# Row norm and first hidden unit of the five message-passing layers, rescheduled across the scalar, tensor and vector engines

A Trainium2 kernel in raw Bass, reviewed for correctness before it was run.

## The reference

~~~python
import numpy as np
import jax
import jax.numpy as jnp
def _softmax(x, axis=-1):
    return jax.nn.softmax(x, axis=axis)
def _gelu(x):
    return jax.nn.gelu(x, approximate=True)
def _silu(x):
    return jax.nn.silu(x)
def _sigmoid(x):
    return jax.nn.sigmoid(x)
def _layernorm(x, axis=-1, eps=1e-05):
    m = jnp.mean(x, axis=axis, keepdims=True)
    v = jnp.var(x, axis=axis, keepdims=True)
    return (x - m) / jnp.sqrt(v + eps)
def _scatter_add(tgt, idx, src, axis=0):
    return tgt.at[idx].add(src)
def _segment_sum(src, seg, n):
    return jax.ops.segment_sum(src, seg, n)
kernel_name = 'mk_gnn_preln_d4_gnn_r32_7c934a'
def setup_inputs(seed: int=0):
    np.random.seed(seed)
    _w = jnp.asarray
    def _rec_inputs():
        import jax
        import jax.numpy as jnp
        _gk = jax.random.key(seed)
        x = -0.000202 + 1 * jax.random.normal(jax.random.fold_in(_gk, 1), (3125, 64), jnp.float32)
        _s = jax.random.randint(jax.random.fold_in(_gk, 2), (25000,), 0, 3125, jnp.int32)
        _d = jax.random.randint(jax.random.fold_in(_gk, 3), (25000,), 0, 3125, jnp.int32)
        _loop = jnp.arange(3125, dtype=jnp.int32)
        src = jnp.concatenate([_s, _d, _loop])
        dst = jnp.concatenate([_d, _s, _loop])
        _o = jnp.argsort(dst, stable=True)
        src = src[_o]
        dst = dst[_o]
        edge_attr_32 = 0.000196303 + 1.00016 * jax.random.normal(jax.random.fold_in(_gk, 12), (53125, 32), jnp.float32)
        return (x, src, dst, edge_attr_32)
    x, src, dst, edge_attr_32 = _rec_inputs()
    def _L0_gnn_setup():
        import jax, jax.numpy as jnp
        import numpy as np
        N_NODES = 3125
        N_EDGES = 50000
        D = 64
        def _sage_layer(h, src, dst, W_self, W_neigh, b, n_nodes):
            msg = h[src]
            agg = jax.ops.segment_sum(msg, dst, num_segments=n_nodes)
            deg = jax.ops.segment_sum(jnp.ones((src.shape[0], 1), h.dtype), dst, num_segments=n_nodes)
            h_neigh = agg / jnp.maximum(deg, 1.0)
            return h @ W_self + h_neigh @ W_neigh + b
        key = jax.random.key(seed)
        ks = jax.random.split(key, 9)
        x = jax.random.normal(ks[0], (N_NODES, D), dtype=jnp.float32)
        src = jax.random.randint(ks[1], (N_EDGES,), 0, N_NODES, dtype=jnp.int64)
        dst = jax.random.randint(ks[2], (N_EDGES,), 0, N_NODES, dtype=jnp.int64)
        s = 1.0 / np.sqrt(D)
        W_self1 = jax.random.normal(ks[3], (D, D), dtype=jnp.float32) * s
        W_neigh1 = jax.random.normal(ks[4], (D, D), dtype=jnp.float32) * s
        b1 = jnp.zeros((D,), dtype=jnp.float32)
        W_self2 = jax.random.normal(ks[5], (D, D), dtype=jnp.float32) * s
        W_neigh2 = jax.random.normal(ks[6], (D, D), dtype=jnp.float32) * s
        b2 = jnp.zeros((D,), dtype=jnp.float32)
        return {'x': x, 'src': src, 'dst': dst, 'W_self1': W_self1, 'W_neigh1': W_neigh1, 'b1': b1, 'W_self2': W_self2, 'W_neigh2': W_neigh2, 'b2': b2}
    _L0_gnn_all = _L0_gnn_setup()
    _L0_gnn_in = {k: v for k, v in _L0_gnn_all.items() if k in ('W_self1', 'W_neigh1', 'b1', 'W_self2', 'W_neigh2', 'b2')}
    del _L0_gnn_all
    def _L1_gnn_setup():
        import jax, jax.numpy as jnp
        import numpy as np
        N_NODES = 3125
        N_EDGES = 50000
        D_IN = 64
        D_HID = 64
        key = jax.random.key(seed)
        k_x, k_e, k_wl, k_wr, k_b = jax.random.split(key, 5)
        x = jax.random.normal(k_x, (N_NODES, D_IN), dtype=jnp.float32)
        edge_index = jax.random.randint(k_e, (2, N_EDGES), 0, N_NODES, dtype=jnp.int64)
        scale = 1.0 / np.sqrt(D_IN)
        W_l = jax.random.uniform(k_wl, (D_IN, D_HID), jnp.float32, -scale, scale)
        W_r = jax.random.uniform(k_wr, (D_IN, D_HID), jnp.float32, -scale, scale)
        b = jax.random.uniform(k_b, (D_HID,), jnp.float32, -scale, scale)
        return {'x': x, 'edge_index': edge_index, 'W_l': W_l, 'W_r': W_r, 'b': b}
    _L1_gnn_all = _L1_gnn_setup()
    _L1_gnn_in = {k: v for k, v in _L1_gnn_all.items() if k in ('W_l', 'W_r', 'b')}
    del _L1_gnn_all
    def _L2_gnn_setup():
        import jax, jax.numpy as jnp
        import numpy as np
        EPS = 0.001
        def _cheb_edge_weights(edge_index, n_nodes):
            row, col = (edge_index[0], edge_index[1])
            mask = (row != col).astype(jnp.float32)
            deg = jax.ops.segment_sum(mask, row, num_segments=n_nodes)
            dinv = jnp.where(deg > 0, jax.lax.rsqrt(jnp.maximum(deg, 1.0)), 0.0)
            return -dinv[row] * dinv[col] * mask
        def _instance_norm(x, gamma, beta):
            m = jnp.mean(x)
            v = jnp.mean(jnp.square(x - m))
            return (x - m) * jax.lax.rsqrt(v + EPS) * gamma + beta
        key = jax.random.key(seed)
        ks = jax.random.split(key, 4)
        N, E, C, D = (50000, 25000, 64, 3)
        x = jax.random.normal(ks[0], (N, C), jnp.float32)
        edge_index = jax.random.randint(ks[1], (2, E), 0, N, jnp.int32)
        W0 = jax.random.normal(ks[2], (D, C, C), jnp.float32) * 0.05
        W1 = jax.random.normal(ks[3], (D, C, C), jnp.float32) * 0.05
        b = jnp.zeros((D, C), jnp.float32)
        gamma = jnp.ones((D,), jnp.float32)
        beta = jnp.zeros((D,), jnp.float32)
        return {'x': x, 'edge_index': edge_index, 'W0': W0, 'W1': W1, 'b': b, 'gamma': gamma, 'beta': beta}
    _L2_gnn_all = _L2_gnn_setup()
    _L2_gnn_in = {k: v for k, v in _L2_gnn_all.items() if k in ('W0', 'W1', 'b', 'gamma', 'beta')}
    del _L2_gnn_all
    def _L3_gnn_setup():
        import jax, jax.numpy as jnp
        import numpy as np
        N, D, E, ED, L = (3125, 64, 25000, 32, 5)
        LN_EPS = 1e-05
        def _leaky(x):
            return jax.nn.leaky_relu(x, negative_slope=0.1)
        key = jax.random.key(seed)
        ks = jax.random.split(key, 16)
        s = 0.05
        return {'x': jax.random.normal(ks[0], (N, D), dtype=jnp.float32), 'edge_index': jax.random.randint(ks[1], (2, E), 0, N, dtype=jnp.int64), 'edge_attr': jax.random.normal(ks[2], (E, ED), dtype=jnp.float32), 'W1': jax.random.normal(ks[3], (L, D, 2 * D), dtype=jnp.float32) * s, 'b1': jnp.zeros((L, 2 * D), dtype=jnp.float32), 'W2': jax.random.normal(ks[4], (L, 2 * D, D), dtype=jnp.float32) * s, 'b2': jnp.zeros((L, D), dtype=jnp.float32), 'We1': jax.random.normal(ks[5], (L, ED, D), dtype=jnp.float32) * s, 'be1': jnp.zeros((L, D), dtype=jnp.float32), 'We2': jax.random.normal(ks[6], (L, D, D), dtype=jnp.float32) * s, 'be2': jnp.zeros((L, D), dtype=jnp.float32), 'res_w': jnp.ones((L,), dtype=jnp.float32), 'dot_scale': jnp.ones((L,), dtype=jnp.float32), 'ln_g': jnp.ones((L, D), dtype=jnp.float32), 'ln_b': jnp.zeros((L, D), dtype=jnp.float32)}
    _L3_gnn_all = _L3_gnn_setup()
    _L3_gnn_in = {k: v for k, v in _L3_gnn_all.items() if k in ('W1', 'b1', 'W2', 'b2', 'We1', 'be1', 'We2', 'be2', 'res_w', 'dot_scale', 'ln_g', 'ln_b')}
    del _L3_gnn_all
    return {'x': x, 'src': src, 'dst': dst, 'edge_attr_32': edge_attr_32, 'L0_gnn_W_self1': _L0_gnn_in['W_self1'], 'L0_gnn_W_neigh1': _L0_gnn_in['W_neigh1'], 'L0_gnn_b1': _L0_gnn_in['b1'], 'L0_gnn_W_self2': _L0_gnn_in['W_self2'], 'L0_gnn_W_neigh2': _L0_gnn_in['W_neigh2'], 'L0_gnn_b2': _L0_gnn_in['b2'], 'L1_gnn_W_l': _L1_gnn_in['W_l'], 'L1_gnn_W_r': _L1_gnn_in['W_r'], 'L1_gnn_b': _L1_gnn_in['b'], 'L2_gnn_W0': _L2_gnn_in['W0'], 'L2_gnn_W1': _L2_gnn_in['W1'], 'L2_gnn_b': _L2_gnn_in['b'], 'L2_gnn_gamma': _L2_gnn_in['gamma'], 'L2_gnn_beta': _L2_gnn_in['beta'], 'L3_gnn_W1': _L3_gnn_in['W1'], 'L3_gnn_b1': _L3_gnn_in['b1'], 'L3_gnn_W2': _L3_gnn_in['W2'], 'L3_gnn_b2': _L3_gnn_in['b2'], 'L3_gnn_We1': _L3_gnn_in['We1'], 'L3_gnn_be1': _L3_gnn_in['be1'], 'L3_gnn_We2': _L3_gnn_in['We2'], 'L3_gnn_be2': _L3_gnn_in['be2'], 'L3_gnn_res_w': _L3_gnn_in['res_w'], 'L3_gnn_dot_scale': _L3_gnn_in['dot_scale'], 'L3_gnn_ln_g': _L3_gnn_in['ln_g'], 'L3_gnn_ln_b': _L3_gnn_in['ln_b']}
def reference(x, src, dst, edge_attr_32, L0_gnn_W_self1, L0_gnn_W_neigh1, L0_gnn_b1, L0_gnn_W_self2, L0_gnn_W_neigh2, L0_gnn_b2, L1_gnn_W_l, L1_gnn_W_r, L1_gnn_b, L2_gnn_W0, L2_gnn_W1, L2_gnn_b, L2_gnn_gamma, L2_gnn_beta, L3_gnn_W1, L3_gnn_b1, L3_gnn_W2, L3_gnn_b2, L3_gnn_We1, L3_gnn_be1, L3_gnn_We2, L3_gnn_be2, L3_gnn_res_w, L3_gnn_dot_scale, L3_gnn_ln_g, L3_gnn_ln_b):
    import jax
    import jax.numpy as jnp
    def _L0_gnn_ref(x, src, dst, W_self1, W_neigh1, b1, W_self2, W_neigh2, b2):
        import jax, jax.numpy as jnp
        import numpy as np
        N_NODES = 3125
        N_EDGES = 50000
        D = 64
        def _sage_layer(h, src, dst, W_self, W_neigh, b, n_nodes):
            msg = h[src]
            agg = jax.ops.segment_sum(msg, dst, num_segments=n_nodes)
            deg = jax.ops.segment_sum(jnp.ones((src.shape[0], 1), h.dtype), dst, num_segments=n_nodes)
            h_neigh = agg / jnp.maximum(deg, 1.0)
            return h @ W_self + h_neigh @ W_neigh + b
        n = x.shape[0]
        h = _sage_layer(x, src, dst, W_self1, W_neigh1, b1, n)
        h = _sage_layer(h, src, dst, W_self2, W_neigh2, b2, n)
        return h
    def _L1_gnn_ref(x, edge_index, W_l, W_r, b):
        import jax, jax.numpy as jnp
        import numpy as np
        N_NODES = 3125
        N_EDGES = 50000
        D_IN = 64
        D_HID = 64
        src = edge_index[0]
        dst = edge_index[1]
        n = x.shape[0]
        msg = x[src]
        s = jax.ops.segment_sum(msg, dst, num_segments=n)
        cnt = jax.ops.segment_sum(jnp.ones((src.shape[0],), x.dtype), dst, num_segments=n)
        agg = s / jnp.maximum(cnt, 1.0)[:, None]
        out = agg @ W_l + x @ W_r + b
        return jax.nn.relu(out)
    def _L2_gnn_ref(x, edge_index, W0, W1, b, gamma, beta):
        import jax, jax.numpy as jnp
        import numpy as np
        EPS = 0.001
        def _cheb_edge_weights(edge_index, n_nodes):
            row, col = (edge_index[0], edge_index[1])
            mask = (row != col).astype(jnp.float32)
            deg = jax.ops.segment_sum(mask, row, num_segments=n_nodes)
            dinv = jnp.where(deg > 0, jax.lax.rsqrt(jnp.maximum(deg, 1.0)), 0.0)
            return -dinv[row] * dinv[col] * mask
        def _instance_norm(x, gamma, beta):
            m = jnp.mean(x)
            v = jnp.mean(jnp.square(x - m))
            return (x - m) * jax.lax.rsqrt(v + EPS) * gamma + beta
        n = x.shape[0]
        row, col = (edge_index[0], edge_index[1])
        w = _cheb_edge_weights(edge_index, n)
        depth = W0.shape[0]
        x1 = None
        for i in range(depth):
            Tx1 = jax.ops.segment_sum(w[:, None] * x[row], col, num_segments=n)
            x = x @ W0[i].T + Tx1 @ W1[i].T + b[i]
            x = _instance_norm(x, gamma[i], beta[i])
            if i == 0:
                x1 = x
            elif i < depth - 1:
                x = jax.nn.relu(x)
        return jax.nn.relu((x + x1) / 2)
    def _L3_gnn_ref(x, edge_index, edge_attr, W1, b1, W2, b2, We1, be1, We2, be2, res_w, dot_scale, ln_g, ln_b):
        import jax, jax.numpy as jnp
        import numpy as np
        N, D, E, ED, L = (3125, 64, 25000, 32, 5)
        LN_EPS = 1e-05
        def _leaky(x):
            return jax.nn.leaky_relu(x, negative_slope=0.1)
        src, dst = (edge_index[0], edge_index[1])
        n = x.shape[0]
        for l in range(W1.shape[0]):
            h = _leaky(x @ W1[l] + b1[l]) @ W2[l] + b2[l]
            e = _leaky(edge_attr @ We1[l] + be1[l]) @ We2[l] + be2[l]
            msg = h[src] * e * dot_scale[l]
            agg = jax.ops.segment_sum(msg, dst, num_segments=n)
            out = x + agg * res_w[l]
            mu = jnp.mean(out, axis=-1, keepdims=True)
            var = jnp.mean(jnp.square(out - mu), axis=-1, keepdims=True)
            x = (out - mu) * jax.lax.rsqrt(var + LN_EPS) * ln_g[l] + ln_b[l]
        return x
    edge_index = jnp.stack([src, dst])
    h = jnp.maximum(_layernorm(x, axis=-1), 0.0)
    x = x + _L0_gnn_ref(h, src, dst, L0_gnn_W_self1, L0_gnn_W_neigh1, L0_gnn_b1, L0_gnn_W_self2, L0_gnn_W_neigh2, L0_gnn_b2)
    h = jnp.maximum(_layernorm(x, axis=-1), 0.0)
    x = x + _L1_gnn_ref(h, edge_index, L1_gnn_W_l, L1_gnn_W_r, L1_gnn_b)
    h = jnp.maximum(_layernorm(x, axis=-1), 0.0)
    x = x + _L2_gnn_ref(h, edge_index, L2_gnn_W0, L2_gnn_W1, L2_gnn_b, L2_gnn_gamma, L2_gnn_beta)
    h = jnp.maximum(_layernorm(x, axis=-1), 0.0)
    x = x + _L3_gnn_ref(h, edge_index, edge_attr_32, L3_gnn_W1, L3_gnn_b1, L3_gnn_W2, L3_gnn_b2, L3_gnn_We1, L3_gnn_be1, L3_gnn_We2, L3_gnn_be2, L3_gnn_res_w, L3_gnn_dot_scale, L3_gnn_ln_g, L3_gnn_ln_b)
    return x
_drawn_inputs = setup_inputs
def setup_inputs(seed=0):
    import zlib
    import numpy as np
    out = dict(_drawn_inputs(seed))
    spreads = {'L0_gnn_b1': (0.0, 0.1),
     'L0_gnn_b2': (0.0, 0.1),
     'L2_gnn_b': (0.0, 0.1),
     'L2_gnn_gamma': (1.0, 0.2),
     'L2_gnn_beta': (0.0, 0.355),
     'L3_gnn_b1': (0.0, 0.1),
     'L3_gnn_b2': (0.0, 0.1),
     'L3_gnn_be1': (0.0, 0.1),
     'L3_gnn_be2': (0.0, 0.1),
     'L3_gnn_res_w': (1.0, 0.2),
     'L3_gnn_dot_scale': (1.0, 0.2),
     'L3_gnn_ln_g': (1.0, 0.2),
     'L3_gnn_ln_b': (0.0, 0.1)}
    factors = {}
    for name, (base, spread) in spreads.items():
        noise = np.random.default_rng([zlib.crc32(name.encode()), seed]).standard_normal(out[name].shape)
        drawn = base * np.exp(spread * noise) if base else spread * noise
        out[name] = jnp.asarray(drawn.astype(out[name].dtype))
    for name, factor in factors.items():
        out[name] = (out[name] * factor).astype(out[name].dtype)
    return out
~~~

## The kernel before

This version passed the check below.

Parts that the change does not touch are left out, as marked.

~~~python
import concourse.bass as bass
from concourse import mybir
from contextlib import ExitStack
NODES, D, EDGES, ED, LAYERS = 3125, 64, 53125, 32, 5
P = 128
NB = -(-NODES // P)
NPAD = NB * P
TILES = -(-EDGES // P)
EPAD = TILES * P
QUAD = 4
QUADS = TILES // QUAD
SLOTS = 4
ROUNDS = QUADS // SLOTS
BANK = 512
STAGES = 2 + 1 + 3 + LAYERS
LAST_BLOCK = NODES - (NB - 1) * P
ROWS = TILES // 4
PAIRS = (NB + 1) // 2
MASKS = 2 * PAIRS
DENSE = STAGES - LAYERS
SPAN = 12
KEYS = NB * SPAN
ACOLS = NODES + SPAN - 1
PW = 3 * D + 2
OUTS = 8
HALF = (NB + 1) // 2
HALVES = (slice(0, HALF), slice(HALF, NB))
CHUNKS = ((0, 8), (8, 16), (16, NB))
COUNTED = 6
EARLY = 16
UNITS = -(-NB // QUAD)
ZEROED = 5
SHARE = 8
assert TILES % (QUAD * SLOTS) == 0
def gnn_program(nc, x, src_t, dst_t, dst_r, attr_t, w_self1, w_neigh1, b_1, w_self2, w_neigh2, b_2,
# ... lines 36 to 38 left out
    ALU, ACT, AX = mybir.AluOpType, mybir.ActivationFunctionType, mybir.AxisListType
    ctx = ExitStack()
    with ctx:
        def sb(name, shape, dt=f32):
            return ctx.enter_context(nc.sbuf_tensor(name, shape, dt))
        def sem(name):
            return ctx.enter_context(nc.semaphore(name))
# ... lines 46 to 50 left out
        table = nc.dram_tensor("table", (NPAD, D), f32, kind="Internal").ap()
        saved_tables = nc.dram_tensor("saved_tables", (P, 5 * TILES), f32, kind="Internal").ap()
        tile_range = nc.dram_tensor("tile_range", (2, TILES), f32, kind="Internal").ap()
# ... lines 54 to 84 left out
        XT = carve([P, NPAD])
# ... lines 86 to 89 left out
        H = carve([P, NB, D])
# ... lines 91 to 101 left out
        RW = carve([P, LAYERS])
        DS = carve([P, LAYERS])
        LGT = carve([P, LAYERS])
        LBT = carve([P, LAYERS])
        LG = carve([P, LAYERS, D])
        LB = carve([P, LAYERS, D])
# ... lines 108 to 140 left out
        X = sb("X", [P, NB, D])
# ... lines 142 to 177 left out
        agg_ps = ctx.enter_context(nc.psum_tensor("agg_ps", [P, 4 * BANK], f32))
        z_ps = ctx.enter_context(nc.psum_tensor("z_ps", [P, 2, BANK], f32))
        e_ps = ctx.enter_context(nc.psum_tensor("e_ps", [P, 2, BANK], f32))
# ... lines 181 to 251 left out
        NQ = -(-NB // QUAD)
# ... lines 253 to 280 left out
        ALL_IN = 16 * (len(weights) + len(nodes))
        block = ctx.enter_context(nc.Block())
        def wait(eng, semaphore, value):
            if not isinstance(value, int) or value > 0:
                eng.wait_ge(semaphore, value)
# ... lines 286 to 298 left out
        def _(sp):
            for to, of in edge_ends:
                sp.dma_start(to, of).then_inc(edges_in, 16)
            sp.wait_ge(consts, 1)
            for to, of in nodes:
                sp.dma_start(to, of).then_inc(loaded, 16)
            sp.wait_ge(dve, 6)
            sp.dma_start(tile_range[0].rearrange("(p g) -> p g", g=4), low_r).then_inc(range_out, 16)
# ... lines 307 to 310 left out
            for to, of in weights:
                sp.dma_start(to, of).then_inc(loaded, 16)
            def program(wide):
                edge_tables = tables.rearrange("p k t -> p (k t)")
# ... lines 315 to 319 left out
                for to, of in late_weights:
                    sp.dma_start(to, of).then_inc(late, 16)
                if wide == 1:
                    sp.wait_ge(late, 16 * (len(late_weights) + 1))
                skipped = DENSE if wide == 1 else 0
                def load_round(s, i):
                    l = s - DENSE + skipped
                    for j in range(SLOTS):
                        wait(sp, gathered[j], i * (16 * QUAD) + 16 * QUAD * ROUNDS * s)
                        sp.dma_start(idx_slot[:, j * QUAD:(j + 1) * QUAD],
                                     idx_all[:, bass.ds((i * SLOTS + j) * QUAD, QUAD)]).then_inc(idx_in[j], 16)
                        if l >= 0:
                            wait(sp, z_ready, i * SLOTS + (QUADS * l + j - SLOTS + 1))
                            sp.dma_start(attr[:, j, :], attr_t[:, bass.ds((i * SLOTS + j) * (QUAD * P), QUAD * P)])\
                              .then_inc(attr_in[j], 16)
# ... lines 335 to 353 left out
        def _(pool):
# ... lines 355 to 378 left out
            def program(wide):
                if wide == 1:
                    ring = SLOTS * QUAD
                    def lows(i):
                        wait(pool, low_ready, i * (ring - ring // SHARE))
                        nc.gpsimd.tensor_copy(low_slot[:, :], src_low[:, bass.ds(i * ring, ring)]).then_inc(low_in, 1)
                        pool.wait_ge(low_in, i + 1)
                        for j in range(ring):
                            if j % SHARE == SHARE - 1:
                                continue
                            if j % OUTS == 0:
                                wait(pool, counted, i * ring + (j - ring + OUTS))
                                pool.sem_inc(lows_seen, 1)
                            nc.gpsimd.tensor_scalar(hot_low[:, j, :], iota_low[:, :],
# ... lines 393 to 396 left out
                    pool.wait_ge(nb_ready, 3 * NQ)
                    for of, at in diagonals:
                        nc.gpsimd.tensor_tensor(at, at, of, ALU.add).then_inc(loops_off, 1)
                for s in range(STAGES - (DENSE if wide == 1 else 0)):
                    pool.wait_ge(table_in, 32 * (s + 1))
                    def gathers(i):
                        for j in range(SLOTS):
                            wait(pool, masked_ready, i * (SLOTS * wide) + wide * (QUADS * s + j - SLOTS + 1))
                            pool.wait_ge(idx_in[j], i * 16 + 16 * (ROUNDS * s + 1))
                            pool.sem_inc(idx_seen, 1)
# ... lines 407 to 415 left out
        def _(act):
            def program(wide):
                def copy_turned(k):
                    for g in range(NQ):
                        b0, n = dims(g)
                        act.wait_ge(turned, NQ * k + g + 1)
                        nc.scalar.activation(XT[:, b0 * P:(b0 + n) * P], z_ps[:, g % 2, 0:n * P], ACT.Copy)\
                          .then_inc(xt_ready, 1)
                roots = [0]
                def root(eps, cols, row):
                    act.wait_ge(root_in, roots[0] + 1)
                    roots[0] += 1
                    t = stat[:, row, 0:cols]
                    nc.scalar.activation(t, t, ACT.Sqrt, bias=eps[:, :]).then_inc(rooted, 1)
                if wide == 1:
                    dense_blocks()
                else:
                    root(zero_bias, NB, 6)
                    root(eps5, NB, 1)
                    copy_turned(0)
                    copy_turned(1)
                    root(eps5, NB, 1)
                    copy_turned(2)
                    root(eps5, NB, 1)
                    for i in range(3):
                        copy_turned(3 + i)
                        act.wait_ge(root_in, roots[0] + 1)
                        roots[0] += 1
                        nc.scalar.activation(part[:, 4:5], part[:, 4:5], ACT.Sqrt, bias=eps3[:, :]).then_inc(rooted, 1)
                def copy_rows(l, k):
                    _, n = dims(2 * k)
                    high = P if n > 1 else D
                    to, of = XT[0:high, k * BANK:k * BANK + n * P], z_ps[0:high, k % 2, 0:n * P]
                    act.wait_ge(rows_turned, (UNITS + 1) // 2 * l + k + 1)
                    if l == 0:
                        nc.scalar.activation(to, of, ACT.Copy).then_inc(rows_copied, 1)
                    else:
                        nc.scalar.activation(to, of, ACT.Identity, bias=LBT[0:high, l - 1:l],
                                             scale=LGT[0:high, l - 1:l]).then_inc(rows_copied, 1)
                def norm_rows(k):
                    def square(c):
                        b0, b1 = CHUNKS[c]
                        act.wait_ge(square_in, len(CHUNKS) * k + c + 1)
                        nc.scalar.activation(cat[:, b0:b1, 0:D], cat[:, b0:b1, D:2 * D], ACT.Square).then_inc(squared, 1)
                    def root_of(c):
                        b0, b1 = CHUNKS[c]
                        act.wait_ge(power_in, len(CHUNKS) * k + c + 1)
                        nc.scalar.activation(stat[:, 1, b0:b1], stat[:, 1, b0:b1], ACT.Sqrt, bias=eps5[:, :],
                                             scale=1.0 / D).then_inc(power_rooted, 1)
                    square(0)
                    square(1)
                    root_of(0)
                    square(2)
                    root_of(1)
                    if k < LAYERS:
                        copy_rows(k, 0)
                    root_of(2)
                for l in range(LAYERS):
                    norm_rows(l)
                    for u in range(UNITS):
                        _, n = dims(u)
                        if u % 2 == 0 and u:
                            copy_rows(l, u // 2)
                        act.wait_ge(hid_ps_ready, UNITS * l + u + 1)
                        wait(act, hid_ready, UNITS * l + u - 1)
                        nc.scalar.activation(hid_z[:, u % 2, 0:n * P], e_ps[:, u % 2, 0:n * P], ACT.Identity,
                                             bias=B1[:, l:l + 1]).then_inc(hid_z_ready, 1)
                    def activate(i):
                        for j in range(SLOTS):
                            act.wait_ge(z_ready, i * SLOTS + (QUADS * l + j + 1))
                            wait(act, e_ready, i * SLOTS + (QUADS * l + j - 1))
                            nc.scalar.activation(act_e[:, j % 2, :], z_ps[:, j % 2, :], ACT.Relu,
                                                 bias=BE1[:, l:l + 1]).then_inc(acted, 1)
                    rounds(act, activate, l == 0)
                norm_rows(LAYERS)
            zero_bias = zero
            def zero_block(c):
                nc.scalar.activation(adj[:, c, :].bitcast(f32), zero[:, 0:1].to_broadcast([P, ACOLS // 2]), ACT.Copy)\
                  .then_inc(adj_zero, 1)
            act.wait_ge(consts, 12)
            for c in early_zero:
                zero_block(c)
            def dense_blocks():
                for c in late_zero[ZEROED:]:
                    if c * ACOLS < 10 * TILES:
                        act.wait_ge(kept, 16)
                    zero_block(c)
                def copy_counts(i):
                    for j in range(SLOTS):
                        act.wait_ge(counted, i * SLOTS + (j + 1))
                        wait(act, added, i * SLOTS + (j - SLOTS + 1))
                        nc.scalar.activation(counts[:, j, :], agg_ps[:, j * BANK:j * BANK + KEYS], ACT.Copy)                          .then_inc(counts_ready, 1)
                rounds(act, copy_counts, True, TILES // SLOTS)
                taken_roots = [0]
                def root(t, eps):
                    taken_roots[0] += 1
                    act.wait_ge(dense_root_in, taken_roots[0])
                    nc.scalar.activation(t, t, ACT.Sqrt, bias=eps[:, :]).then_inc(dense_rooted, 1)
                def copy_cat(s, g):
                    _, n = dims(g)
                    act.wait_ge(cat_turned, NQ * s + g + 1)
                    wait(act, cat_out, NQ * s + max(0, g - 1))
                    nc.scalar.activation(turned_rows[:, g % 2, 0:n * P], z_ps[:, g % 2, 0:n * P], ACT.Copy)                      .then_inc(cat_copied, 1)
                splits = [0]
                def split(scaled):
                    first = splits[0] * 6
                    splits[0] += 1
                    for k in range(3):
                        for h, b in enumerate(HALVES):
                            act.wait_ge(rest_in, first + 2 * k + h + 1)
                            of = cat[:, b, D:2 * D] if scaled or k else cat[:, b, 0:D]
                            nc.scalar.activation(parts[:, b, k * D:(k + 1) * D], of, ACT.Copy)\
                              .then_inc(parts_ready if k == 2 else cast, 1)
                root(stat[:, 1, :], eps5)
                split(False)
                for s in range(DENSE):
                    for it in range(1, NQ + 2):
                        if s == 2 and it == COUNTED:
                            root(stat[:, 6, :], zero)
                        if it <= NQ:
                            copy_cat(s, it - 1)
                        if s in (1, 2) and it >= 2 and it != NQ:
                            root(stat[:, 1, 0:dims(it - 2)[1] + (QUAD if it > NQ else 0)], eps5)
                    if s >= 3:
                        root(part[:, 4:5], eps3)
                    if s < DENSE - 1:
                        split(s >= 2)
            branch(act, program)
        @block.tensor
        def _(pe):
            def program(wide):
# ... lines 547 to 557 left out
                def count_edges(i):
                    ring = SLOTS * QUAD
                    for j in range(ring):
# ... lines 561 to 564 left out
                        pe.wait_ge(key_ready, i * ring + (j + 1))
                        wait(pe, counts_ready, i * ring + (j - SLOTS + 1))
                        nc.tensor.matmul(agg_ps[:, j % SLOTS * BANK:j % SLOTS * BANK + KEYS], hot_low[:, j, :],
                                         hot_key[:, j % 4, :], start=True, stop=True).then_inc(counted, 1)
                def dense_stage(s):
                    for g in range(NQ + 2):
                        if g < NQ:
                            b0, n = dims(g)
                            wait(pe, nb_taken, s * NQ + max(0, g - 1))
                            for b in range(n):
                                lo = (b0 + b) * P
                                m = min(P, ACOLS - lo)
                                for c in range(NB):
                                    if g == 0 and b == 0 and c in (0, HALF):
                                        pe.wait_ge(parts_ready, s * 2 + (1 if c == 0 else 2))
                                    at = g % 2 * 2 * BANK + b * (BANK // 2)
# ... lines 581 to 583 left out
                        if 1 <= g <= NQ:
                            b0, n = dims(g - 1)
                            pe.wait_ge(cat_ready, s * NQ + g)
                            wait(pe, cat_copied, s * NQ + max(0, g - 2))
                            for b in range(n):
                                last = nc.tensor.transpose(z_ps[:, (g - 1) % 2, b * P:(b + 1) * P], cat[:, b0 + b, :],
                                                           ident[:, :])
                            last.then_inc(cat_turned, 1)
                        if g >= 2:
                            _, n = dims(g - 2)
                            pe.wait_ge(cat_copied, s * NQ + (g - 1))
                            wait(pe, cat_taken, s * NQ + max(0, g - 3))
                            for b in range(n):
                                last = nc.tensor.matmul(e_ps[:, g % 2, b * D:(b + 1) * D],
                                                        turned_rows[:, g % 2, b * P:(b + 1) * P], weight_of(s),
                                                        start=True, stop=True)
# ... lines 600 to 607 left out
                def turn(k, rows_of, width):
                    pe.wait_ge(node_in, k + 1)
                    for g in range(NQ):
                        b0, n = dims(g)
                        if g >= 2:
                            pe.wait_ge(xt_ready, NQ * k + g - 1)
# ... lines 614 to 635 left out
                def windows(i):
                    if wide > 1:
                        return None
                    _, at = nc.values_load_multi_w_load_instructions(
                        window_at[0:1, bass.ds(i * SLOTS * QUAD, SLOTS * QUAD)], engines=[pe.engine],
                        min_val=0, max_val=4 * BANK - 2 * D, bass_reorder=False,
                        skip_runtime_bounds_check_because="it comes from a block, and no block lies further")
                    return at
                def project(k, lhs, weight, ready):
                    for g in range(NQ):
                        b0, n = dims(g)
                        ready(g)
                        for b in range(n):
# ... lines 649 to 677 left out
                for l in range(LAYERS):
                    s = s0 + l
                    def turn_rows(k):
                        wait(pe, rows_copied, (UNITS + 1) // 2 * l + k - 1)
                        pe.wait_ge(rows_in, len(CHUNKS) * l + min(k + 1, len(CHUNKS)))
                        for b in range(8 * k, min(8 * k + 8, NB), 2):
                            width = min(2, NB - b) * D
                            last = nc.tensor.transpose(z_ps[0:width, k % 2, (b // 2 - 4 * k) * P:(b // 2 - 4 * k + 1) * P],
                                                       rows_buf[:, b * D:b * D + width], ident[:, :])
                        last.then_inc(rows_turned, 1)
                    def hidden(u):
                        _, n = dims(u)
                        k, high = u // 2, (P if n > 1 else D)
                        pe.wait_ge(rows_copied, (UNITS + 1) // 2 * l + k + 1)
                        if u >= 2:
                            pe.wait_ge(hid_z_ready, UNITS * l + u - 1)
                        nc.tensor.matmul(e_ps[:, u % 2, 0:n * P], W1[0:high, l, u % 2, :],
                                         XT[0:high, k * BANK:k * BANK + n * P], start=True, stop=True)\
                          .then_inc(hid_ps_ready, 1)
                    def rows_out(u):
                        _, n = dims(u)
                        pe.wait_ge(hid_ready, UNITS * l + u + 1)
                        for k in range(n):
                            b = 8 * (u // 2) + u % 2 + 2 * k
                            last = nc.tensor.matmul(agg_ps[:, b * D:(b + 1) * D], hid[:, u % QUAD, k * P:(k + 1) * P],
                                                    W2[:, l, :], start=True, stop=True)
                        if u % 2 == 1 or u == UNITS - 1:
                            last.then_inc(rows_projected, 1)
                    turn_rows(0)
                    if l == 0:
                        pe.wait_ge(hidden_weights_ready, 1)
                    for u in range(UNITS):
                        if u % 2 == 0 and u + 2 < UNITS + 1:
                            turn_rows(u // 2 + 1)
                        hidden(u)
                        if u >= 2:
                            rows_out(u - 2)
                    rows_out(UNITS - 2)
                    rows_out(UNITS - 1)
                    base = QUADS * l
                    pe.wait_ge(cleared, s0 * 2 + l + 1)
                    def first_product(i, j):
                        i, j = i + j // SLOTS, j % SLOTS
                        pe.wait_ge(attr_in[j], 16 * (ROUNDS * l + i + 1))
                        wait(pe, acted, i * SLOTS + (base + j - 1))
                        nc.tensor.matmul(z_ps[:, j % 2, :], WE1[:, l, :, :], attr[:, j, :], start=True, stop=True)\
                          .then_inc(z_ready, 1)
                    def second_product(i, j):
                        i, j = i + j // SLOTS, j % SLOTS
                        pe.wait_ge(acted, i * SLOTS + (base + j + 1))
                        wait(pe, msg_ready, i * (SLOTS * wide) + wide * (base + j - 1))
                        nc.tensor.matmul(e_ps[:, j % 2, :], pick[:, :], bc(BE2s[:, l, :], 1, 2 * QUAD),
                                         start=True, stop=False, skip_group_check=True)
                        for k in range(QUAD):
                            last = nc.tensor.matmul(e_ps[:, j % 2, k * 2 * D:(k + 1) * 2 * D],
                                                    act_e[:, j % 2, k * P:(k + 1) * P], WE2[:, l, :, :],
                                                    start=False, stop=True, skip_group_check=True)
                        last.then_inc(e_ready, 1)
                    first_product(0, 0)
                    first_product(0, 1)
                    second_product(0, 0)
                    def products(i):
# ... lines 740 to 754 left out
        def _(v):
# ... lines 756 to 760 left out
            V = nc.vector
# ... lines 762 to 765 left out
            link(V.tensor_copy(dstr_f[:, :, :], dstr_i[:, :, :]))
            link(V.tensor_reduce(low_r[:, :], dstr_f[:, :, :], AX.X, ALU.min))
            link(V.tensor_reduce(high_r[:, :], dstr_f[:, :, :], AX.X, ALU.max))
            for i_t, f_t, lo, hi in ((src_i, src_f, src_lo, src_hi), (dst_i, dst_f, dst_lo, dst_hi)):
                link(V.tensor_copy(f_t[:, :], i_t[:, :]))
# ... lines 771 to 797 left out
            link(V.tensor_scalar(window_f[:, :], cmp[:, :], float(SPAN), None, ALU.is_ge))
            link(V.tensor_reduce(spread[:, 0:1], window_f[:, :], AX.X, ALU.max))
            link(V.tensor_scalar(window_f[:, :], cmp[:, :], 1.0, None, ALU.is_lt))
            link(V.tensor_reduce(spread[:, 1:2], window_f[:, :], AX.X, ALU.max))
            link(V.tensor_tensor(window_f[:, 0:TILES - 1], last_node[:, 0:TILES - 1], first_node[:, 1:TILES], ALU.is_gt))
            link(V.tensor_reduce(spread[:, 2:3], window_f[:, 0:TILES - 1], AX.X, ALU.max))
            link(V.tensor_reduce(spread[:, 3:4], spread[:, 0:3], AX.X, ALU.max))
            v.wait_ge(consts, 17)
            v.wait_ge(adj_zero, len(early_zero))
            V.tensor_copy(spread_i[:, :], spread[:, 3:4]).then_inc(flag_ready, 1)
            began = steps[0]
            def program(wide):
# ... lines 810 to 845 left out
                def gathered_degrees():
                    for w in range(2 * wide):
                        link(V.tensor_scalar(masks[:, :, w], dst_hi[:, :], float(w), None, ALU.is_equal))
                    def hist(i):
                        for j in range(2):
                            wait(v, hist_done, i * 2 + (j - 1))
                            t = bass.ds((i * 2 + j) * QUAD, QUAD)
                            for hot, lo in ((onehot, dst_lo), (onehot_src, src_lo)):
# ... lines 854 to 864 left out
                def count_edges():
# ... lines 866 to 879 left out
                    def tiles(i, last=False):
# ... lines 881 to 884 left out
                        for j in range(ring):
                            if not last or j + ahead < ring:
                                wait(v, counted, i * ring + (j + ahead - 3))
                                hot_keys(i, j + ahead)
                            if j % 2 == 0:
                                v.wait_ge(counts_ready, i * ring + (j + 2))
                            wait(v, added, i * ring + j)
                            to = adj[:, :, bass.ds(first[j], SPAN)]
                            V.tensor_tensor(to, to, counts[:, j % SLOTS, :].rearrange("p (c n) -> p c n", n=SPAN),
# ... lines 894 to 898 left out
                def per_node(t):
                    return bc(t, 2, D)
                def norm(to, of, centred, relu, last=None):
                    n = to.shape[1]
                    mean, power = stat[:, 0, 0:n], stat[:, 1, 0:n]
# ... lines 904 to 1002 left out
                def norm_all(i, to, scratch):
# ... lines 1004 to 1009 left out
                    link(V.tensor_reduce(stat[:, 2, :], scratch, AX.X, ALU.add))
                    give(V.tensor_reduce(part[:, 1:2], stat[:, 2, :], AX.X, ALU.add), sum_in)
                    v.wait_ge(summed, 2 * i + 2)
                    root(V.tensor_scalar(part[:, 4:5], z_ps[:, 0, 0:1], 1.0 / (NODES * D), None, ALU.mult))
# ... lines 1014 to 1024 left out
                def edges(s, l):
                    def quads(i):
                        for j in range(SLOTS):
                            t = bass.ds((i * SLOTS + j) * QUAD, QUAD)
                            wait(v, scattered, i * (SLOTS * wide) + wide * (QUADS * s + j - 1))
                            V.tensor_tensor(onehot[:, j % 2, :, :], bc(iota_lo[:, :], 1, QUAD), bc(dst_lo[:, t], 2, P),
                                            ALU.is_equal).then_inc(hot_ready, 1)
                            v.wait_ge(gathered[j], i * (16 * QUAD) + 16 * QUAD * (ROUNDS * s + 1))
                            for w in range(wide):
# ... lines 1034 to 1037 left out
                                if l < 0:
                                    wait(v, scattered, units + (u - 1))
                                else:
                                    wait(v, msg_ready, units + (ue - 1))
                                V.tensor_tensor(masked[:, at, :, :, :], bc(rows[:, j, :, :], 2, 2),
                                                bc(by_block[:, t, 2 * w:2 * w + 2], 3, D), ALU.mult)\
# ... lines 1044 to 1048 left out
                                v.wait_ge(masked_ready, units + (u + 1))
                                wait(v, scattered, units + (u - 1))
                                V.tensor_tensor(msg[:, at, :, :, :], masked[:, at, :, :, :],
                                                e_ps[:, j % 2, :].rearrange("p (k w d) -> p k w d", k=QUAD, w=2),
                                                ALU.mult).then_inc(msg_ready, 1)
                    rounds(v, quads, s == 0 or l == 0)
# ... lines 1055 to 1069 left out
                def gathered_stages():
                    norm(H[:, :, :], X[:, :, :], S0[:, :, :], True, table_due)
                    for s in range(3):
# ... lines 1073 to 1081 left out
                        if s == 2:
                            link(V.tensor_scalar(H[:, :, :], H[:, :, :], 0.0, None, ALU.max))
                        if s:
                            link(V.tensor_tensor(X[:, :, :], X[:, :, :], H[:, :, :], ALU.add))
# ... lines 1086 to 1090 left out
                    for i in range(3):
# ... lines 1092 to 1100 left out
                        link(V.tensor_tensor(own, own, per_node(real[:, :]), ALU.mult))
                        link(V.tensor_reduce(stat[:, 2, :], own, AX.X, ALU.add))
                        norm_all(i, own, neighbours)
                        if i == 0:
                            link(V.tensor_copy(X1[:, :, :], cat[:, :, 0:D]))
                        if i == 1:
                            link(V.tensor_scalar(cat[:, :, 0:D], cat[:, :, 0:D], 0.0, None, ALU.max))
                if wide == 1:
                    count_edges()
                    dense_stages()
                else:
                    v.wait_ge(loaded, ALL_IN)
                    hidden_weights()
                    gathered_degrees()
                    gathered_stages()
                link(V.tensor_tensor(neighbours, X1[:, :, :], own, ALU.add))
                link(V.tensor_scalar(neighbours, neighbours, 0.5, 0.0, ALU.mult, ALU.max))
                link(V.tensor_tensor(X[:, :, :], X[:, :, :], neighbours, ALU.add))
                normed = rows_buf[:, :].rearrange("p (b d) -> p b d", d=D)
                def take_rows(l, j):
                    scale = RW[:, l:l + 1]
                    if wide > 1:
                        b = slice(*CHUNKS[j])
                        sums = agg_ps[:, b.start * D:b.stop * D].rearrange("p (b d) -> p b d", d=D)
                        link(V.scalar_tensor_tensor(H[:, b, :], sums, scale, X1[:, b, :], ALU.mult, ALU.add))
                        return
                    for k in ((0, 1), (2,), (3,))[j]:
                        b0, n, view = agg_view()[k]
                        link(V.scalar_tensor_tensor(H[:, b0:b0 + n, :], view, scale, X1[:, b0:b0 + n, :],
                                                    ALU.mult, ALU.add))
                        if k:
                            before = agg_ps[:, (k - 1) * BANK + 7 * D:k * BANK]
                            link(V.scalar_tensor_tensor(H[:, b0, :], before, scale, H[:, b0, :], ALU.mult, ALU.add))
                def norm_rows(k, of, relu, take):
                    cut = [slice(b0, b1) for b0, b1 in CHUNKS]
                    def centre(j):
                        c = cut[j]
                        take(j)
                        link(V.tensor_reduce(stat[:, 0, c], of[:, c, :], AX.X, ALU.add))
                        V.scalar_tensor_tensor(neighbours[:, c, :], per_node(stat[:, 0, c]), -1.0 / D, of[:, c, :],
                                               ALU.mult, ALU.add).then_inc(square_in, 1)
                    def power(j):
                        c = cut[j]
                        v.wait_ge(squared, len(cut) * k + j + 1)
                        V.tensor_reduce(stat[:, 1, c], own[:, c, :], AX.X, ALU.add).then_inc(power_in, 1)
                        if relu:
                            link(V.tensor_scalar(neighbours[:, c, :], neighbours[:, c, :], 0.0, None, ALU.max))
                    def scale(j):
                        c = cut[j]
                        v.wait_ge(power_rooted, len(cut) * k + j + 1)
                        link(V.reciprocal(stat[:, 1, c], stat[:, 1, c]))
                        V.tensor_tensor(normed[:, c, :], neighbours[:, c, :], per_node(stat[:, 1, c]),
                                        ALU.mult).then_inc(rows_in, 1)
                    centre(0)
                    centre(1)
                    power(0)
                    centre(2)
                    scale(0)
                    power(1)
                    scale(1)
                    power(2)
                    scale(2)
                norm_rows(0, X[:, :, :], True, lambda j: None)
                if wide == 1:
                    hidden_weights()
                def rows_done(l, k):
                    b = slice(8 * k, min(8 * k + 8, NB))
                    v.wait_ge(rows_projected, (UNITS + 1) // 2 * l + k + 1)
                    return V.tensor_tensor(H[:, b, :], agg_ps[:, b.start * D:b.stop * D].rearrange("p (b d) -> p b d", d=D),
                                           bc(B2[:, l, :], 1, b.stop - b.start), ALU.add)
                for l in range(LAYERS):
                    s = l if wide == 1 else DENSE + l
                    for u in range(UNITS):
                        _, n = dims(u)
                        v.wait_ge(hid_z_ready, UNITS * l + u + 1)
                        V.scalar_tensor_tensor(hid[:, u % QUAD, 0:n * P], hid_z[:, u % 2, 0:n * P], 0.1,
                                               hid_z[:, u % 2, 0:n * P], ALU.mult, ALU.max).then_inc(hid_ready, 1)
                        if u == 4:
                            rows_done(l, 0)
                    rows_done(l, 1).then_inc(early_due, 1)
                    rows_done(l, 2)
                    give(rows_done(l, 3), table_due)
                    if l == 0:
                        edge_weights()
                    clear()
                    v.wait_ge(rows_in, len(CHUNKS) * (l + 1))
                    if l == 0:
                        link(V.tensor_copy(X1[:, :, :], normed))
                    else:
                        link(V.tensor_tensor(X1[:, :, :], normed, bc(LG[:, l - 1, :], 1, NB), ALU.mult))
                        link(V.tensor_tensor(X1[:, :, :], X1[:, :, :], bc(LB[:, l - 1, :], 1, NB), ALU.add))
                    if l == 0 and wide > 1:
                        for w in range(2 * wide):
                            link(V.tensor_scalar(masks[:, :, w], dst_hi[:, :], float(w), None, ALU.is_equal))
                    edges(s, l)
                    norm_rows(l + 1, H[:, :, :], False, lambda j: take_rows(l, j))
                v.wait_ge(rows_in, len(CHUNKS) * (LAYERS + 1))
                link(V.tensor_tensor(X1[:, :, :], normed, bc(LG[:, LAYERS - 1, :], 1, NB), ALU.mult))
                link(V.tensor_tensor(X1[:, :, :], X1[:, :, :], bc(LB[:, LAYERS - 1, :], 1, NB), ALU.add))
                V.tensor_tensor(X[:, :, :], X[:, :, :], X1[:, :, :], ALU.add).then_inc(out_due, 1)
            branch(v, program)
_OUTS = [((3125, 64), "float32")]
def kernel(**inputs):
    import numpy as np
# ... lines 1205 to 1228 left out
    for name, v in arrays.items():
        arrays[name] = v = np.ascontiguousarray(v)
        args.append(nc.dram_tensor(name, v.shape, mb.dt.from_np(v.dtype), kind="ExternalInput").ap())
    for i, (shape, dtype) in enumerate(_OUTS):
        args.append(nc.dram_tensor(f"out_{i}", shape, mb.dt.from_np(np.dtype(dtype)), kind="ExternalOutput").ap())
# ... lines 1234 to 1237 left out
~~~

## The change

The change shortens the path from a layer's row norm to its hidden product. The vector engine's norm is split into `total`, `centre`, `power` and `scale`, interleaved so that the first chunk's rows are ready sooner. The tensor engine issues `hidden(u)` ahead of the next `turn_rows`. The scalar engine and, after the first layer, the vector engine process hidden unit 0 (`bias_hidden`, `leaky`) while the last norm chunk is still in progress.

~~~diff
--- before.py
+++ after.py
@@ -451,8 +451,14 @@
                         nc.scalar.activation(to, of, ACT.Copy).then_inc(rows_copied, 1)
                     else:
                         nc.scalar.activation(to, of, ACT.Identity, bias=LBT[0:high, l - 1:l],
                                              scale=LGT[0:high, l - 1:l]).then_inc(rows_copied, 1)
+                def bias_hidden(l, u):
+                    _, n = dims(u)
+                    act.wait_ge(hid_ps_ready, UNITS * l + u + 1)
+                    wait(act, hid_ready, UNITS * l + u - 1)
+                    nc.scalar.activation(hid_z[:, u % 2, 0:n * P], e_ps[:, u % 2, 0:n * P], ACT.Identity,
+                                         bias=B1[:, l:l + 1]).then_inc(hid_z_ready, 1)
                 def norm_rows(k):
                     def square(c):
                         b0, b1 = CHUNKS[c]
                         act.wait_ge(square_in, len(CHUNKS) * k + c + 1)
@@ -462,25 +468,23 @@
                         act.wait_ge(power_in, len(CHUNKS) * k + c + 1)
                         nc.scalar.activation(stat[:, 1, b0:b1], stat[:, 1, b0:b1], ACT.Sqrt, bias=eps5[:, :],
                                              scale=1.0 / D).then_inc(power_rooted, 1)
                     square(0)
+                    root_of(0)
                     square(1)
-                    root_of(0)
-                    square(2)
-                    root_of(1)
                     if k < LAYERS:
                         copy_rows(k, 0)
+                    root_of(1)
+                    square(2)
+                    if k < LAYERS:
+                        bias_hidden(k, 0)
                     root_of(2)
                 for l in range(LAYERS):
                     norm_rows(l)
-                    for u in range(UNITS):
-                        _, n = dims(u)
-                        if u % 2 == 0 and u:
+                    for u in range(1, UNITS):
+                        if u % 2 == 0:
                             copy_rows(l, u // 2)
-                        act.wait_ge(hid_ps_ready, UNITS * l + u + 1)
-                        wait(act, hid_ready, UNITS * l + u - 1)
-                        nc.scalar.activation(hid_z[:, u % 2, 0:n * P], e_ps[:, u % 2, 0:n * P], ACT.Identity,
-                                             bias=B1[:, l:l + 1]).then_inc(hid_z_ready, 1)
+                        bias_hidden(l, u)
                     def activate(i):
                         for j in range(SLOTS):
                             act.wait_ge(z_ready, i * SLOTS + (QUADS * l + j + 1))
                             wait(act, e_ready, i * SLOTS + (QUADS * l + j - 1))
@@ -706,11 +710,11 @@
                     turn_rows(0)
                     if l == 0:
                         pe.wait_ge(hidden_weights_ready, 1)
                     for u in range(UNITS):
+                        hidden(u)
                         if u % 2 == 0 and u + 2 < UNITS + 1:
                             turn_rows(u // 2 + 1)
-                        hidden(u)
                         if u >= 2:
                             rows_out(u - 2)
                     rows_out(UNITS - 2)
                     rows_out(UNITS - 1)
@@ -1130,14 +1134,20 @@
                                                     ALU.mult, ALU.add))
                         if k:
                             before = agg_ps[:, (k - 1) * BANK + 7 * D:k * BANK]
                             link(V.scalar_tensor_tensor(H[:, b0, :], before, scale, H[:, b0, :], ALU.mult, ALU.add))
+                def leaky(l, u):
+                    _, n = dims(u)
+                    v.wait_ge(hid_z_ready, UNITS * l + u + 1)
+                    V.scalar_tensor_tensor(hid[:, u % QUAD, 0:n * P], hid_z[:, u % 2, 0:n * P], 0.1,
+                                           hid_z[:, u % 2, 0:n * P], ALU.mult, ALU.max).then_inc(hid_ready, 1)
                 def norm_rows(k, of, relu, take):
                     cut = [slice(b0, b1) for b0, b1 in CHUNKS]
+                    def total(j):
+                        take(j)
+                        link(V.tensor_reduce(stat[:, 0, cut[j]], of[:, cut[j], :], AX.X, ALU.add))
                     def centre(j):
                         c = cut[j]
-                        take(j)
-                        link(V.tensor_reduce(stat[:, 0, c], of[:, c, :], AX.X, ALU.add))
                         V.scalar_tensor_tensor(neighbours[:, c, :], per_node(stat[:, 0, c]), -1.0 / D, of[:, c, :],
                                                ALU.mult, ALU.add).then_inc(square_in, 1)
                     def power(j):
                         c = cut[j]
@@ -1150,15 +1160,20 @@
                         v.wait_ge(power_rooted, len(cut) * k + j + 1)
                         link(V.reciprocal(stat[:, 1, c], stat[:, 1, c]))
                         V.tensor_tensor(normed[:, c, :], neighbours[:, c, :], per_node(stat[:, 1, c]),
                                         ALU.mult).then_inc(rows_in, 1)
+                    total(0)
                     centre(0)
+                    total(1)
+                    power(0)
                     centre(1)
-                    power(0)
+                    scale(0)
+                    total(2)
+                    power(1)
                     centre(2)
-                    scale(0)
-                    power(1)
                     scale(1)
+                    if k < LAYERS and not relu:
+                        leaky(k, 0)
                     power(2)
                     scale(2)
                 norm_rows(0, X[:, :, :], True, lambda j: None)
                 if wide == 1:
@@ -1169,13 +1184,10 @@
                     return V.tensor_tensor(H[:, b, :], agg_ps[:, b.start * D:b.stop * D].rearrange("p (b d) -> p b d", d=D),
                                            bc(B2[:, l, :], 1, b.stop - b.start), ALU.add)
                 for l in range(LAYERS):
                     s = l if wide == 1 else DENSE + l
-                    for u in range(UNITS):
-                        _, n = dims(u)
-                        v.wait_ge(hid_z_ready, UNITS * l + u + 1)
-                        V.scalar_tensor_tensor(hid[:, u % QUAD, 0:n * P], hid_z[:, u % 2, 0:n * P], 0.1,
-                                               hid_z[:, u % 2, 0:n * P], ALU.mult, ALU.max).then_inc(hid_ready, 1)
+                    for u in range(1 if l else 0, UNITS):
+                        leaky(l, u)
                         if u == 4:
                             rows_done(l, 0)
                     rows_done(l, 1).then_inc(early_due, 1)
                     rows_done(l, 2)
~~~

## The check

The check is the build for the chip, then a run in the instruction-level simulator with its race detector on. The run must end, and the outputs must be finite and agree with the reference within bounds. The ways it can end:

A. it passes
B. a data race: two accesses to the same memory (SBUF, PSUM or DRAM) that nothing orders, a PSUM bank conflict among them
C. a semaphore race: a wait that different increments can meet, or an increment or clear that is not ordered with a wait and can change what the wait sees
D. deadlock or hang: instructions wait on each other for ever, whether the build finds the cycle, the simulator stops, or the run times out
E. NaN or inf turns up in an output or on the way
F. wrong values: finite, but they differ from the reference by more than the check allows
G. a read of memory that was never written or still holds another tile's data, or an access out of bounds
H. the build refuses the kernel: no space, an operand or instruction that the hardware rules do not allow, or a check of the builder such as low-precision accumulation
I. the chip stops the program with an error

## The review, before the run

Sizes: NB = 25, UNITS = 7, three chunks, four row copies per layer. Tiles average about 7.5 destination nodes against SPAN = 12, so the drawn graph should take `wide == 1`.

**Layers l ≥ 1, waits.**
- Vector: square_in 3l+1, power 0, square_in 3l+2, scale 0 (rows_in 3l+1), power 1, square_in 3l+3, scale 1 (rows_in 3l+2), `leaky(l, 0)`, power 2, scale 2.
- Scalar: square 0, root 0, square 1, `copy_rows(l, 0)`, root 1, square 2, `bias_hidden(l, 0)`, root 2.
- Tensor: `turn_rows(0)` needs rows_in 3l+1. `hidden(0)` needs rows_copied 4l+1. `turn_rows(1)` needs rows_in 3l+2, which scale 1 gives before `leaky(l, 0)`.
- `turn_rows(2)` needs rows_in 3l+3. It follows `hidden(2)`, which needs only rows_copied 4l+2 and hid_z_ready 7l+1.
- No cycle here. Totals are unchanged: seven hid_z_ready and seven hid_ready per layer, with `range(1 if l else 0, UNITS)` matching the moved call.

**Buffers for l ≥ 1.**
- `hid_z` slot 0 was last read by `leaky(l-1, 6)`. The wait of 7l-1 alone does not cover that read, but the earlier square_in wait is a later vector increment and does.
- `e_ps` slot 0 was last read by the message multiply, ordered through rows_in and rows_copied.
- `rows_out(0)` may write `agg_ps` only after hid_ready 7l+1. `leaky(l, 0)` follows `total(2)`, so every `take_rows` read is over.
- `z_ps` slots: `turn_rows(k)` waits rows_copied 4l+k-1, which covers the copy two back. The earlier `acted` waits cover the edge phase.
- `hid` slot 0 was last read by `rows_out(4)` of the previous layer. The vector engine has waited for that through rows_projected.

**Norm operands.** `total` is linked before `centre`. `power` waits on `squared`, and `scale` waits on `power_rooted`. The in-place ReLU runs after the square has read `neighbours`. The arithmetic is unchanged.

**Layer 0, `wide == 1`: least trust.** The scalar side uses `if k < LAYERS: bias_hidden(k, 0)`, which includes k = 0, and this stands before `root_of(2)`. Tracing it:

1. Scalar stops in `bias_hidden(0, 0)` at `act.wait_ge(hid_ps_ready, UNITS * l + u + 1)`, value 1.
2. Only `hidden(0)` on the tensor engine can give that. It comes after `if l == 0: pe.wait_ge(hidden_weights_ready, 1)`.
3. The vector engine calls `hidden_weights()` under `if wide == 1:`, after `norm_rows(0, X[:, :, :], True, lambda j: None)` has been fully issued.
4. That norm ends in `scale(2)`, which waits `v.wait_ge(power_rooted, len(cut) * k + j + 1)`, value 3.
5. The third power_rooted increment is `root_of(2)`, queued on the scalar engine behind step 1.

The Trainium skill's PSUM page says the ScalarE and VectorE queues are strict FIFO, so neither `root_of(2)` nor `hidden_weights()` can overtake. At the stop power_rooted is 2, hid_ps_ready is 0 and hidden_weights_ready is 0.

The old order survived because the scalar norm waited only on `copy_rows(0, 0)`. That needs `turn_rows(0)`, which is issued before the weights wait. The first `hid_ps_ready` wait came after `root_of(2)`.

The vector side skips its early `leaky` at k = 0 through `not relu`, but the scalar side has no matching exclusion. The `wide > 1` path calls `hidden_weights()` before the gathered stages and would not stall.

The body of `hidden_weights` is among the omitted lines. An increment of `hidden_weights_ready` from another engine would break the cycle. The matching name, its call on the vector engine in both branches and the single-count wait make that unlikely.

**Other kinds.** No shape, dtype or allocation changes, so a build refusal or an uninitialised read is unlikely. Races are closed above.

Chances: A 6%, B 2%, C 1%, D 89%, E 0.5%, F 0.5%, G 0.5%, H 0.4%, I 0.1%.

Forecast: D

## The result

The version deadlocked.

~~~text
DeadlockException: Deadlock detected!
simulate(): machine quiescent with 13 timeline(s) still parked — deadlock:
  core 0 I-126: parked on SemWait { wait: SyncWait { sync_type: semaphore, id: 109, ant_name: Some("early_due"), wait_mode: sem_ge_imm, wait_value: Some(1), wait_reg: None }, receive_overhead_ns: 0 }
  core 0 I-1636: parked on SemWait { wait: SyncWait { sync_type: semaphore, id: 111, ant_name: Some("table_in"), wait_mode: sem_ge_imm, wait_value: Some(32), wait_reg: None }, receive_overhead_ns: 8 }
  core 0 I-17957: parked on SemWait { wait: SyncWait { sync_type: semaphore, id: 139, ant_name: Some("power_rooted"), wait_mode: sem_ge_imm, wait_value: Some(3), wait_reg: None }, receive_overhead_ns: 7 }
  core 0 I-17959: parked on DeviceAcquire { device: Engine { engine: DVE, component: WAIT_STAGE }, role: OTHER, parts: DeviceParts { mask: 65535, mode: 0 } }
  core 0 I-17961: parked on DeviceAcquire { device: Engine { engine: DVE, component: WAIT_STAGE }, role: OTHER, parts: DeviceParts { mask: 65535, mode: 0 } }
  core 0 I-17963: parked on DeviceAcquire { device: Engine { engine: DVE, component: WAIT_STAGE }, role: OTHER, parts: DeviceParts { mask: 65535, mode: 0 } }
  core 0 I-17965: parked on DeviceAcquire { device: Engine { engine: DVE, component: WAIT_STAGE }, role: OTHER, parts: DeviceParts { mask: 65535, mode: 0 } }
  core 0 I-3379: parked on SemWait { wait: SyncWait { sync_type: semaphore, id: 143, ant_name: Some("hid_ps_ready"), wait_mode: sem_ge_imm, wait_value: Some(1), wait_reg: None }, receive_overhead_ns: 8 }
  core 0 I-3381: parked on DeviceAcquire { device: Engine { engine: Activation, component: WAIT_STAGE }, role: OTHER, parts: DeviceParts { mask: 65535, mode: 0 } }
  core 0 I-3383: parked on DeviceAcquire { device: Engine { engine: Activation, component: WAIT_STAGE }, role: OTHER, parts: DeviceParts { mask: 65535, mode: 0 } }
  core 0 I-3385: parked on DeviceAcquire { device: Engine { engine: Activation, component: WAIT_STAGE }, role: OTHER, parts: DeviceParts { mask: 65535, mode: 0 } }
  core 0 I-3387: parked on DeviceAcquire { device: Engine { engine: Activation, component: WAIT_STAGE }, role: OTHER, parts: DeviceParts { mask: 65535, mode: 0 } }
  core 0 I-6672: parked on SemWait { wait: SyncWait { sync_type: semaphore, id: 166, ant_name: Some("hidden_weights_ready"), wait_mode: sem_ge_imm, wait_value: Some(1), wait_reg: None }, receive_overhead_ns: 12 }
  Core 0: PE waits for DVE, DVE waits for ACT, ACT waits for PE.
  The program has branches, so an instruction said to be still to come may never run.
[cut]
~~~

## The repair

A later version passed the same check. Against the failing version:

~~~diff
--- before.py
+++ after.py
@@ -469,21 +469,23 @@
                         nc.scalar.activation(stat[:, 1, b0:b1], stat[:, 1, b0:b1], ACT.Sqrt, bias=eps5[:, :],
                                              scale=1.0 / D).then_inc(power_rooted, 1)
                     square(0)
                     root_of(0)
                     square(1)
                     if k < LAYERS:
                         copy_rows(k, 0)
                     root_of(1)
                     square(2)
-                    if k < LAYERS:
+                    if 0 < k < LAYERS:
                         bias_hidden(k, 0)
                     root_of(2)
+                    if k == 0:
+                        bias_hidden(k, 0)
                 for l in range(LAYERS):
                     norm_rows(l)
                     for u in range(1, UNITS):
                         if u % 2 == 0:
                             copy_rows(l, u // 2)
                         bias_hidden(l, u)
                     def activate(i):
                         for j in range(SLOTS):
                             act.wait_ge(z_ready, i * SLOTS + (QUADS * l + j + 1))
~~~

## Why

**The fault.** In the scalar engine's `norm_rows(k)` the change places hidden unit 0 ahead of the last square root:

`if k < LAYERS:` / `bias_hidden(k, 0)` / `root_of(2)`

The guard includes k = 0. In the narrow path, layer 0 has a dependency that later layers lack. The tensor engine may not start `hidden(0)` until `hidden_weights_ready` reaches 1, and the vector engine prepares those weights only after its whole first norm.

**Code order on each engine at layer 0.**
- Scalar: `square(2)`, then the `hid_ps_ready` wait inside `bias_hidden(0, 0)`, then `root_of(2)`. The last of these gives the third `power_rooted` increment.
- Tensor: `turn_rows(0)`, then `pe.wait_ge(hidden_weights_ready, 1)`, then `hidden(0)`, which gives the first `hid_ps_ready`.
- Vector: `scale(2)` at the end of `norm_rows(0, X[:, :, :], True, lambda j: None)`, then `hidden_weights()` under `if wide == 1:`.

**The wait values.** `scale(2)` waits for `len(cut) * k + j + 1` = 3·0 + 2 + 1 = 3. `bias_hidden(0, 0)` waits for 7·0 + 0 + 1 = 1. The tool shows `power_rooted` parked at 3, `hid_ps_ready` at 1 and `hidden_weights_ready` at 1.

So the scalar engine waits for the tensor engine's product. The tensor engine waits for the weights, which stand after `scale(2)` on the vector engine. The vector engine waits for `root_of(2)`, which stands behind the scalar engine's own wait. The tool closes the same ring: "PE waits for DVE, DVE waits for ACT, ACT waits for PE."

The `DeviceAcquire` entries for DVE and Activation are instructions held up at those two engines' wait stages. The `early_due` wait of 1 and the `table_in` wait of 32 are downstream. `rows_done(l, 1)` increments `early_due` and `rows_done(l, 3)` gives `table_due`, and both come after `hidden_weights()`. A `table_in` wait of 32 is also the one for s = 0, so no stage had been gathered. That fits the `wide == 1` path, whose gather loop skips the six dense stages.

**The repair.** `if 0 < k < LAYERS:` keeps the early call for layers 1 to 4. The added `if k == 0:` issues `bias_hidden(k, 0)` after `root_of(2)`. Now `root_of(2)` needs only the third `power_in`. `power(2)` gives that once `square(2)` is done, and `square(2)` stands earlier on the scalar engine. `scale(2)` then passes, `hidden_weights()` runs, `hidden(0)` follows, and `bias_hidden(0, 0)` finds its product.

No wait was dropped and the number of increments is unchanged. The order itself is corrected, so this is a cure and not a silenced check.

**Unrelated lines.** The repair leaves these as they were, and the repaired version passed:
- the split of the norm into `total` and `centre`;
- the new vector order, and `leaky(k, 0)` under `if k < LAYERS and not relu:`;
- the swap of `hidden(u)` and `turn_rows`. The tensor engine's weights wait stands before that loop in both versions.

**Not settled.** The body of `hidden_weights` is left out. That the vector engine gives `hidden_weights_ready` rests on the call site, the name, and the tool's "PE waits for DVE". The `wide > 1` path calls `hidden_weights()` before the gathered stages and by reading would not close this ring, but no run shown takes it.

## On a chip

By reading, the program would also hang on a chip, because three engines wait on semaphores that only instructions queued behind those waits can raise, and the Trainium skill's page "Debugging Trainium Hangs" lists an unsatisfiable set of semaphore waits as a cause of hangs. This rests on the code and that page; not run on a chip.

## The review in hindsight

The review was right. The decisive step was to walk layer 0 apart from layers 1 to 4 and to place `pe.wait_ge(hidden_weights_ready, 1)` against the point where the vector engine calls `hidden_weights()`. It then noted that `root_of(2)` was "queued on the scalar engine behind step 1", which closes the ring.

Its predicted stop, "power_rooted is 2, hid_ps_ready is 0 and hidden_weights_ready is 0", fits the three parked waits of 3, 1 and 1. It also contrasted the vector side's `not relu` exclusion with the scalar guard that lacked one. That is the distinction the repair restores with `0 < k < LAYERS`.

Its clearance of layers 1 to 4 is supported too: the repaired version keeps that schedule and passed. It marked the omitted body of `hidden_weights` as an open assumption, and the tool's summary agrees with the assumption.

## What to carry to other kernels

When a wait is moved earlier in an engine's queue, list every increment that now stands behind it, and follow the producer of the awaited value across the other engines to see whether it needs one of them. Do this separately for the first trip, where one-time preparation such as weights may come later than in the steady state. When one step is moved early on two engines, compare the guards: here the vector side left out the first layer and the scalar side did not.
